# A change to a kernel

A Trainium2 kernel in raw Bass. Each change is traced through the code before it is run; then its result is given, and at the end why.

## The inputs

From the reference program:

~~~python
kernel_name = 'mk_gnn_ffn_d2_gnn_r8_08fe4e'
~~~

The reference program's inputs, by name, type and shape:

~~~text
x: float32 [6250, 256]
src: int32 [106250]
dst: int32 [106250]
edge_attr_64: float32 [106250, 64]
edge_weight: float32 [106250]
L0_gnn_W_edge: float32 [64, 256]
L0_gnn_W_rel: float32 [256, 256]
L0_gnn_b_rel: float32 [256]
L0_gnn_W_root: float32 [256, 256]
L0_gnn_gamma: float32 [256]
L0_gnn_beta: float32 [256]
L0_gnn_W_res: float32 [256, 256]
L0_ffn_Wg: float32 [256, 8]
L0_ffn_bg: float32 [8]
L0_ffn_W1: float32 [8, 256, 512]
L0_ffn_b1: float32 [8, 512]
L0_ffn_W2: float32 [8, 512, 256]
L0_ffn_b2: float32 [8, 256]
L1_gnn_W: float32 [256, 256]
L1_gnn_b: float32 [256]
L1_gnn_W1: float32 [256, 256]
L1_gnn_b1: float32 [256]
L1_gnn_W2: float32 [256, 256]
L1_gnn_b2: float32 [256]
L1_ffn_W1: float32 [256, 1024]
L1_ffn_b1: float32 [1024]
L1_ffn_Wg: float32 [1024, 8]
L1_ffn_bg: float32 [8]
L1_ffn_Wd: float32 [8, 1024, 256]
L1_ffn_bd: float32 [8, 256]
~~~

## The kernel

This version passes the check below. Parts that the changes do not touch are left out, as marked.

~~~python
from contextlib import ExitStack
import numpy as np
import concourse.bass as bass
from concourse import mybir
FP32 = mybir.dt.float32
BF16 = mybir.dt.bfloat16
FP16 = mybir.dt.float16
I32 = mybir.dt.int32
I16 = mybir.dt.int16
ALU = mybir.AluOpType
ACT = mybir.ActivationFunctionType
AX = mybir.AxisListType
EngineType = mybir.EngineType
P = 128
D = 256
KD = D // P
NODES = 6250
TILES = -(-NODES // P)
NODES_PAD = TILES * P
SLOTS = TILES + 1
EDGES = 106250
COLS = 832
# ... lines 23 to 26 left out
PAIR = 2
WIDTH = PAIR * P
AHEAD = 8
# ... lines 30 to 33 left out
TAB_NEED, TAB_TILE, TAB_SLOT, TAB_FREE = range(4)
EPS = 1e-5
HALVES = 2
HALF = EDGES_PAD // HALVES
RANK_BLOCKS = 16
# ... lines 39 to 41 left out
SORTS = HALVES * RANK_BLOCKS
UNITS = -(-(RANK_LEN + TILES * (RUN - 1)) // (RUN * P))
# ... lines 44 to 59 left out
GROUP = 7
GROUPS = TILES // GROUP
WIDE = 512
WIDES = -(-NODES_PAD // WIDE)
EXPERTS = 8
TOP0, TOP1 = 2, 1
HID0, HID1 = 512, 1024
CHUNKS0 = -(-((NODES_PAD * TOP0 + EXPERTS * (P - 1)) // P) // 2) * 2
# ... lines 68 to 73 stand in the diff
    return static(i) and i == 0
def pairs(eng, n, body):
    body(0, 0)
    body(1, 1)
    if n >= 4:
        with eng.Fori(1, n // 2) as i:
            body(i * 2, 0)
            body(i * 2 + 1, 1)
    if n % 2:
        body(n - 1, 0)
def unrolled(eng, n, body):
    whole = n // AHEAD
# ... lines 86 to 90 left out
class Core:
    def __init__(self, nc, ctx):
        self.nc, self.ctx, self.live = nc, ctx, []
    def sb(self, ctx, name, shape, dt):
        return ctx.enter_context(self.nc.sbuf_tensor(name, shape, dt))
    def ps(self, ctx, name, shape, dt=FP32):
        return ctx.enter_context(self.nc.psum_tensor(name, shape, dt))
    def sem(self, name):
        s = self.nc.alloc_semaphore(name=name)
        self.live.append(s)
        return s
# ... lines 102 to 105 left out
    def dram(self, name, shape, dt):
        return self.nc.dram_tensor(name, shape, dt, kind="Internal").ap()
# ... lines 108 to 113 left out
def tiles_view(a):
    return a.rearrange("(g a p) d -> g p a d", a=GROUP, p=P)
# ... lines 116 to 123 left out
def old(t, k):
    return not static(t) or t >= k
# ... lines 126 to 133 left out
def straight(eng, n, depth, body):
    for s in range(n + depth - 1):
        body(At(s, s % SLOT, None, n))
# ... lines 137 to 143 stand in the diff
        passed = c.sem(name + "_passed")
        loaded = [c.sem(f"{name}_loaded{u}") for u in range(2)]
        if ys is not None:
            r = c.sb(ctx, name + "_r", [P, 2, top, GROUP, D], FP32)
            z = c.sb(ctx, name + "_z", [P, 2, GROUP, D], FP32)
            at = c.sb(ctx, name + "_at", [P, 2, GROUP, top], I32)
            got = [c.sem(f"{name}_got{u}") for u in range(2)]
            stored = [c.sem(f"{name}_stored{u}") for u in range(2)]
# ... lines 152 to 158 stand in the diff
                y = c.sb(ctx, name + "_y", [P, 2, GROUP, D], FP32)
                turns = [range(a, min(a + 2, GROUP)) for a in range(0, GROUP, 2)]
                pt = [c.ps(ctx, f"{name}_pt{b}", [P, 2, KD, P]) for b in range(len(turns))]
# ... lines 162 to 176 left out
        block = ctx.enter_context(nc.Block())
        if beside is not None:
            beside(block)
        @block.sync
        def _(sp):
            def body(g, u):
# ... lines 183 to 190 stand in the diff
                    if old(g, 2):
                        pool.wait_ge(added, g - 1)
                    pool.tensor_copy(at[:, u], place[:, bass.ds(g * GROUP, GROUP)]).then_inc(staged, 1)
                    pool.wait_ge(staged, g + 1)
                    pool.sem_inc(passed, 1)
                    for t in range(GROUP):
                        for k in range(top):
                            pool.indirect_dma_start(
                                out=r[:, u, k, t], out_offset=None, in_=ys,
                                in_offset=bass.IndirectOffsetOnAxis(ap=at[:, u, t, k:k + 1], axis=0)).then_inc(got[u], 16)
                pairs(pool, GROUPS, body)
        @block.vector
        def _(dve):
            def body(g, u):
                if ys is not None:
                    dve.wait_ge(got[u], (g // 2) * per + per)
                    r0 = r[:, u, 0]
                    if prob is None:
                        nc.vector.tensor_tensor(r0, r0, r[:, u, 1], ALU.add).then_inc(partly, 1)
                    else:
                        nc.vector.tensor_tensor(r0, r0, prob[:, bass.ds(g * GROUP, GROUP)].unsqueeze(2).broadcast_to([P, GROUP, D]),
                                                ALU.mult).then_inc(partly, 1)
                    dve.wait_ge(partly, g + 1)
                    dve.wait_ge(loaded[u], (g // 2) * 16 + 16)
                    if old(g, 2):
                        dve.wait_ge(stored[u], (g // 2) * 16)
                        if norm is not None:
                            dve.wait_ge(normed, g - 1)
                    nc.vector.tensor_tensor(z[:, u], r0, x[:, u], ALU.add).then_inc(added, 1)
                    dve.wait_ge(added, g + 1)
                    rows = z
                else:
                    dve.wait_ge(loaded[u], (g // 2) * 16 + 16)
# ... lines 224 to 232 left out
                dve.sem_inc(passed, 1)
# ... lines 234 to 239 left out
                if row_scale is not None:
                    nc.vector.tensor_tensor(rs[:, u], rs[:, u], row_scale[:, bass.ds(g * GROUP, GROUP)],
                                            ALU.mult).then_inc(inverse, 1)
# ... lines 243 to 254 left out
        def _(act):
            def put(dst, g, tile, u, sem):
                act.dma_start(tiles_view(dst)[bass.ds(g, 1)].rearrange("o p a d -> p (o a) d"), tile[:, u]).then_inc(sem[u], 16)
            def body(g, u):
# ... lines 259 to 266 left out
                nc.scalar.activation(sd[:, u], mv[:, u, :, 1], ACT.Sqrt, bias=eps[:, 0:1]).then_inc(root, 1)
# ... lines 268 to 275 left out
                if old(g, 2):
                    act.wait_ge(turned_out[u], (g // 2) * 16)
                    act.sem_inc(passed, 1)
                for b, tiles in enumerate(turns):
                    act.wait_ge(turned, g * len(turns) + (b + 1))
                    act.sem_inc(passed, 1)
                    nc.scalar.activation(tt[:, u, :, tiles[0] * P:(tiles[-1] + 1) * P].rearrange("p k (a n) -> p a k n", n=P),
                                         pt[b][:, 0:len(tiles)], ACT.Copy).then_inc(copied, 1)
                act.wait_ge(copied, g * len(turns) + len(turns))
                act.sem_inc(passed, 1)
# ... lines 286 to 297 left out
            def _(pe):
                def body(g, u):
                    pe.wait_ge(normed, g + 1)
                    for b, tiles in enumerate(turns):
                        if old(g, 1):
                            pe.wait_ge(copied, g * len(turns) + (b + 1 - len(turns)))
                        for a in tiles:
                            for k in range(KD):
                                last = nc.tensor.transpose(pt[b][:, a % 2, k], y[:, u, a, k * P:(k + 1) * P], ident[:])
                        last.then_inc(turned, 1)
                pairs(pe, GROUPS, body)
@phase
def finish_graph(c, name, x_in, h_t, scale, shift, xn_t, w_res, ident, mv, x_out, beside=None):
    nc = c.nc
    with ExitStack() as ctx:
        x = c.sb(ctx, name + "_x", [P, SLOT, D], FP32)
# ... lines 314 to 318 left out
        po = [c.ps(ctx, f"{name}_po{u}", [P, KD, P]) for u in range(2)]
        loaded = [c.sem(f"{name}_loaded{u}") for u in range(SLOT)]
        stored = [c.sem(f"{name}_stored{u}") for u in range(SLOT)]
# ... lines 322 to 327 left out
        passed = c.sem(name + "_passed")
        block = ctx.enter_context(nc.Block())
# ... lines 330 to 332 left out
        def _(sp):
            def body(at):
                if now := at(0):
                    t, v, i = now
                    if old(t, SLOT):
                        sp.wait_ge(added, t - (SLOT - 1))
                    sp.dma_start(x[:, v], tile_rows(x_in, t)).then_inc(loaded[v], 16)
            pipeline(sp, TILES, 1, body)
# ... lines 341 to 412 left out
        x = c.sb(ctx, name + "_x", [P, SLOT, D], FP32)
# ... lines 414 to 423 left out
        po = [c.ps(ctx, f"{name}_po{u}", [P, 512]) for u in range(2)]
        pz = [c.ps(ctx, f"{name}_pz{u}", [P, KD, P]) for u in range(2)]
        loaded = [c.sem(f"{name}_loaded{u}") for u in range(SLOT)]
        stored = [c.sem(f"{name}_stored{u}") for u in range(SLOT)]
# ... lines 428 to 436 left out
        biased = c.sem(name + "_biased")
        added = c.sem(name + "_added")
        stats = c.sem(name + "_stats")
        passed = c.sem(name + "_passed")
        block = ctx.enter_context(nc.Block())
        @block.sync
        def _(sp):
            def body(at):
                if now := at(0):
                    t, v, i = now
                    if old(t, SLOT):
                        sp.wait_ge(biased, t - (SLOT - 1))
                    sp.dma_start(x[:, v], tile_rows(x_in, t)).then_inc(loaded[v], 16)
                if now := at(4):
                    t, v, i = now
                    sp.wait_ge(added, t + 1)
                    sp.dma_start(tile_rows(x_out, t), y[:, v]).then_inc(stored[v], 16)
            straight(sp, TILES, 5, body)
            for v in range(SLOT):
                sp.wait_ge(stored[v], 16 * ((TILES + SLOT - 1 - v) // SLOT))
# ... lines 457 to 500 left out
        def _(act):
            act.wait_ge(w_merged, 1)
            act.sem_inc(passed, 1)
            def body(at):
                if now := at(1):
                    t, v, i = now
                    act.wait_ge(second, t + 1)
                    if old(t, SLOT):
                        act.wait_ge(third, t - (SLOT - 1))
                    for m in range(KD):
                        last = nc.scalar.activation(h[:, v, m], pb[v % 2][:, m], ACT.Relu, bias=b_both[:, m:m + 1])
                    last.then_inc(relued, 1)
            straight(act, TILES, 2, body)
# ... lines 514 to 557 left out
def gate_pass(c, name, x_in, mv, eps, xn, scores, ident, wg, bg_row, w1=None, b1=None, beside=None):
# ... lines 559 to 562 left out
        x = c.sb(ctx, name + "_x", [P, SLOT, D], FP32)
# ... lines 564 to 574 left out
        loaded = [c.sem(f"{name}_loaded{u}") for u in range(SLOT)]
        stored = [c.sem(f"{name}_stored{u}") for u in range(SLOT)]
# ... lines 577 to 582 left out
        kept = c.sem(name + "_kept")
        passed = c.sem(name + "_passed")
        block = ctx.enter_context(nc.Block())
# ... lines 586 to 589 left out
            def body(at):
                if now := at(0):
                    t, v, i = now
                    if old(t, SLOT):
                        sp.wait_ge(normed, t - (SLOT - 1))
                    sp.dma_start(x[:, v], tile_rows(x_in, t)).then_inc(loaded[v], 16)
                if now := at(2):
                    t, v, i = now
                    sp.wait_ge(normed, t + 1)
                    sp.dma_start(tile_rows(xn, t), y[:, v]).then_inc(stored[v], 16)
# ... lines 600 to 681 left out
    def __init__(self, c, name, items, after=None):
        self.items, self.sem, self.after = items, c.nc.alloc_semaphore(name=name + "_fetched"), after
    def start(self, block):
        @block.sync
        def _(sp):
            if self.after is not None:
                sp.wait_ge(*self.after)
            for tile, src in self.items:
                sp.dma_start(tile, src).then_inc(self.sem, 16)
    def finish(self, block):
        @block.scalar
        def _(act):
            act.wait_ge(self.sem, 16 * len(self.items))
# ... lines 695 to 707 left out
        parts = c.sb(ctx, "ids_parts", [P, 4, COLS], I32)
        ew = c.sb(ctx, "ids_ew", [P, 3, COLS], FP32)
        loaded = c.sem("ids_loaded")
# ... lines 711 to 716 left out
        stored = c.sem("ids_stored")
        block = ctx.enter_context(nc.Block())
        @block.sync
        def _(sp):
            sp.dma_start(cols[:, 0], src_cols).then_inc(loaded_cols, 16)
            sp.dma_start(s_i[:], src_flat.rearrange("(p j) -> p j", p=P)).then_inc(loaded, 16)
            sp.dma_start(ew[:, 0], ew_cols).then_inc(loaded_ew, 16)
            sp.wait_ge(made, 1)
            sp.dma_start(ids_src.rearrange("(p j) -> p j", p=P), t_b[:]).then_inc(stored, 16)
            sp.wait_ge(shifted, 2)
            sp.dma_start(rec0.rearrange("(p j) w -> p (j w)", p=P), r0[:].rearrange("p j w -> p (j w)")).then_inc(stored, 16)
            sp.wait_ge(stored, 32)
        @block.scalar
        def _(act):
            act.dma_start(cols[:, 1], dst_cols).then_inc(loaded_cols, 16)
            act.dma_start(d_i[:], dst_flat.rearrange("(p j) -> p j", p=P)).then_inc(loaded, 16)
# ... lines 733 to 763 left out
    def __init__(self, c, ctx, name, consts, tab, lent=None):
        self.bucket, self.steps, self.ones, self.tab = consts["bucket"], consts["steps"], consts["ones"], tab
# ... lines 766 to 802 left out
        self.flat, self.at = flat, 0
# ... lines 804 to 808 left out
class Counts:
    BLOCK = RANK_COLS
    def __init__(self, c, ctx, carve, dst_flat, dst_tiles, src_tiles, pieces, deg_in, consts, tab, unsorted, src_part):
        self.c, self.dst_flat, self.consts, self.unsorted, self.src_part = c, dst_flat, consts, unsorted, src_part
        self.tiles, self.pieces, self.deg_in = (dst_tiles, src_tiles), pieces, deg_in
# ... lines 814 to 827 left out
    def beside(self, block):
        c, nc, consts = self.c, self.c.nc, self.consts
        K, B = RANK_BLOCKS, self.BLOCK
        ids, tile_ids, falls, hit, pc = self.ids, self.tile_ids, self.falls, self.hit, self.pc
        loaded = c.sem("ct_loaded")
        set_up = c.sem("ct_set_up")
        hits = c.sem("ct_hits")
        counted = c.sem("ct_counted")
# ... lines 836 to 857 left out
            nc.vector.tensor_copy(self.tile_of[:], consts["iota"][:, 0:BUCKETS].unsqueeze(2).broadcast_to([P, BUCKETS, B]))
# ... lines 859 to 904 left out
            nc.tensor.matmul(self.pt[0][0:1, 1:2], self.most[:], consts["ones"][:, 0:1], start=True, stop=True)
            pe.wait_ge(small_done, 1)
            nc.tensor.matmul(self.pt[0][:, 0:1], consts["before"][:], self.cnt[:], start=True, stop=True).then_inc(product, 1)
# ... lines 908 to 914 left out
        at = c.sb(ctx, name + "_attr", [PAIR * ATTR, P], FP32)
        rows = c.sb(ctx, name + "_rows", [P, PAIR, D], FP32)
# ... lines 917 to 928 left out
        passed = c.sem(name + "_passed")
        block = ctx.enter_context(nc.Block())
# ... lines 931 to 941 left out
        def _(sp):
            def body(n):
                sp.wait_ge(added, n * GROUPS + 1)
                sp.dma_start(rb[:].rearrange("p k w -> p (k w)"),
                             rec.rearrange("(q k) w -> q (k w)", k=PAIR)[bass.ds(n * P, P), :]).then_inc(got_rec, 16)
                sp.dma_start(at[:], attr_pairs[:, bass.ds(n * P, P)]).then_inc(got_at, 16)
            general(EngineType.SP, sp, body)
        @block.gpsimd
        def _(pool):
            def body(n):
                pool.wait_ge(got_rec, n * 16 + 16)
                pool.sem_inc(passed, 1)
                for k in range(PAIR):
                    pool.indirect_dma_start(out=rows[:, k], out_offset=None, in_=table,
                                            in_offset=bass.IndirectOffsetOnAxis(ap=rb[:, k, 0:1], axis=0)).then_inc(got_rows, 16)
            general(EngineType.Pool, pool, body)
# ... lines 958 to 996 left out
class EdgeSort:
    SLOTS = PERIOD * (RANK_BLOCKS + 1) + 1
    def __init__(self, c, ctx, name, ids, consts, pieces, part, sorted_, dest, tab, zero_fill):
        K = RANK_BLOCKS
        self.c, self.consts, self.pieces, self.part, self.sorted_, self.dest, self.zero_fill = c, consts, pieces, part, sorted_, dest, zero_fill
# ... lines 1002 to 1004 left out
        self.run = c.sb(ctx, name + "_run", [P, HALF_LEN], FP16)
        self.reached_run = c.sb(ctx, name + "_reached_run", [P, 1], FP32)
        self.place = c.sb(ctx, name + "_place", [P, 2, HALF_LEN], FP16)
        self.halves = c.sb(ctx, name + "_halves", [P, HALVES], FP16)
        self.runs_i = c.sb(ctx, name + "_runs_i", [P, 2, K], I32)
        self.runs = c.sb(ctx, name + "_runs", [P, K], FP32)
# ... lines 1011 to 1030 left out
        self.py = c.ps(ctx, name + "_py", [P, 512])
# ... lines 1032 to 1036 left out
        self.loaded = [c.sem(f"{name}_loaded{u}") for u in range(2)]
# ... lines 1038 to 1052 left out
        self.kept = c.sem(name + "_kept")
# ... lines 1054 to 1062 left out
        nc, K, consts = self.c.nc, RANK_BLOCKS, self.consts
        runs, first, end, tot, px, py = self.runs, self.first, self.end, self.tot, self.px, self.py
# ... lines 1065 to 1069 left out
        nc.vector.tensor_copy(self.high_of[:], consts["iota"][:, 0:HIGH].unsqueeze(2).broadcast_to([P, HIGH, TWICE]))
        nc.vector.tensor_copy(self.halves[:], consts["halves"][:]).then_inc(self.set_up, 1)
# ... lines 1072 to 1084 left out
        then(nc.vector.tensor_tensor_scan(end[:, 3], consts["ones"][:, 0:K], end[:, 2], tot[:, 1:2], ALU.mult, ALU.add))
# ... lines 1086 to 1089 left out
            nc.vector.tensor_scalar(self.leap[:, :, h], px[:, 0:K], consts["halves"][:, h:h + 1], None, ALU.mult)
# ... lines 1091 to 1094 left out
        nc, K, consts = self.c.nc, RANK_BLOCKS, self.consts
# ... lines 1096 to 1098 left out
        nc.tensor.matmul(self.py[:, 0:1], consts["before"][:], self.tot[:, 0:1], start=True, stop=True).then_inc(self.product, 1)
# ... lines 1100 to 1112 left out
        nc.vector.tensor_scalar(self.hit[:], self.ids_b[:, v], self.consts["bucket"][:, 0:1], None, ALU.is_equal).then_inc(self.hits, 1)
# ... lines 1114 to 1117 left out
        nc.vector.tensor_tensor_scan(self.run[:], self.consts["ones"][:, 0:1].broadcast_to([P, HALF_LEN]), self.hit[:], start[:, 0:1], ALU.mult, ALU.add).then_inc(self.scanned, 1)
# ... lines 1119 to 1181 left out
        whole = self.pick_lo[:, v].rearrange("p c n -> p (c n)")
# ... lines 1183 to 1200 left out
        self.c.nc.vector.tensor_scalar(self.reach[:], self.consts["iota"][:, 0:UNITS * P], self.first[:, k:k + 1], None,
                                       ALU.is_ge).then_inc(self.reached, 1)
# ... lines 1203 to 1212 left out
        at = self.px[:, 64:64 + UNITS * 2 * HALVES].rearrange("p (j h) -> p h j", h=2 * HALVES)
# ... lines 1214 to 1229 left out
    def tensor_slot(self, pe, n):
        k, r = divmod(n, PERIOD)
        K = RANK_BLOCKS
# ... lines 1233 to 1240 left out
    def scalar_slot(self, act, n):
        k, r = divmod(n, PERIOD)
        K = RANK_BLOCKS
# ... lines 1244 to 1277 left out
def aggregate_edges(c, name, table, rec, rec_words, blocks, steps, tab, node_ids, agg, attr_pairs=None, w_edge=None, beside=None, sort=None):
    nc = c.nc
    U = AHEAD
# ... lines 1281 to 1283 left out
        rows = c.sb(ctx, name + "_rows", [P, U, PAIR, D], FP32)
# ... lines 1285 to 1301 left out
        passed = c.sem(name + "_passed")
# ... lines 1303 to 1329 left out
            def body(g0, i, us):
                for u in us:
                    if not opening(i):
                        if u % 4 == 0:
                            free = numbers(EngineType.SP, TAB_FREE, g0 + u, min(4, us[-1] + 1 - u), 1, steps)
                        sp.wait_ge(summed, free[u % 4] & (1024 - 1))
                    sp.dma_start(rb[:, u].rearrange("p k w -> p (k w)"), rec_pairs[bass.ds((g0 + u) * P, P), :]).then_inc(got_rec[u], 16)
                    if u >= LANDING:
                        landing(u - LANDING, i)
                    elif not opening(i):
                        landing(u - LANDING + U, i - 1)
# ... lines 1341 to 1346 left out
                def body(s0, i, us):
                    for u in us:
                        if u % 4 == 0:
                            need = numbers(EngineType.Activation, TAB_NEED, s0 + u, min(4, us[-1] + 1 - u), 1, blocks)
                        after(act, summed, s0 + u, U)
                        act.dma_start(at[:, u], attr_pairs[:, bass.ds(need[u % 4] * P - P, P)]).then_inc(got_at[u], 16)
                        if (n := slot_after(u, i)) is not None:
                            sort.scalar_slot(act, n)
# ... lines 1355 to 1361 left out
        def _(pool):
            row_word = 0 if with_attr else 1
            def body(g0, i, us):
                for u in us:
                    pool.wait_ge(got_rec[u], i * 16 + 16)
                    pool.sem_inc(passed, 1)
                    for k in range(PAIR):
                        pool.indirect_dma_start(
                            out=rows[:, u, k], out_offset=None, in_=table,
                            in_offset=bass.IndirectOffsetOnAxis(ap=rb[:, u, k, row_word:row_word + 1], axis=0),
                        ).then_inc(got_rows[u], 16)
            repeated(pool, blocks, body)
# ... lines 1374 to 1496 left out
        def _(sp):
            for g in range(WIDES):
                n = slice(g * WIDE, g * WIDE + width(g))
                sp.dma_start(xn_t[:, :, n], xnt_in[:, :, n]).then_inc(got_xn[g], 16)
# ... lines 1501 to 1525 left out
        def _(act):
            for g in range(WIDES):
                act.wait_ge(multiplied, g + 1)
                for m in range(KD):
                    nc.scalar.activation(agg_t[:, m, g * WIDE:g * WIDE + width(g)], ph[g % 2][m][:, 0:width(g)], ACT.Relu,
                                         bias=b_rel[:, m:m + 1]).then_inc(relued, 1)
            act.wait_ge(small, 1)
            nc.scalar.activation(sd[:], mv[:, :, 1], ACT.Sqrt, bias=eps[:, 0:1]).then_inc(root, 1)
# ... lines 1534 to 1588 left out
class Degrees:
# ... lines 1590 to 1603 left out
    def beside(self, block):
# ... lines 1605 to 1652 left out
        def _(act):
            act.wait_ge(small, 4)
            nc.scalar.activation(self.sd[:], self.deg[:, 3], ACT.Sqrt).then_inc(root, 1)
            act.wait_ge(small, 7)
            act.dma_start(self.dinv_row.rearrange("(t p) -> t p", p=P), self.by_tile[:]).then_inc(stored, 16)
            act.wait_ge(stored, 16)
        @block.tensor
        def _(pe):
            def body(g, u):
                pe.wait_ge(weighted, g + 1)
                for j in range(UNROLL):
                    last = nc.tensor.matmul(self.pd[:, 0:3 * BUCKETS], self.node[:, u, :, j],
                                            self.weighted[:, u, j].rearrange("p f t -> p (f t)"),
                                            start=static(g) and g == 0 and j == 0, stop=False, skip_group_check=True)
                last.then_inc(multiplied, 1)
            pairs(pe, N, body)
            pe.wait_ge(small, 6)
            nc.tensor.transpose(self.pt[0:TILES, 0:P], self.dinv[:], self.ident[:]).then_inc(multiplied, 1)
@phase
def choose(c, name, scores, top, chunks, consts, place, expert, prob=None, beside=None):
    nc = c.nc
    E = EXPERTS
    with ExitStack() as ctx:
# ... lines 1676 to 1698 left out
        def _(act):
            if prob is not None:
                act.wait_ge(done, 2)
                nc.scalar.activation(probs[:, 1], probs[:, 0], ACT.Exp).then_inc(raised, 1)
# ... lines 1703 to 1761 left out
        def _(pe):
            pe.wait_ge(done, (6 if prob is not None else 1) + 3)
            m = mask[:].rearrange("p t e -> p (t e)")
# ... lines 1765 to 1790 stand in the diff
                if old(g, 2):
# ... lines 1792 to 1819 stand in the diff
        po = [c.ps(ctx, f"{name}_po{u}", [P, 512]) for u in range(2)]
        loaded = [c.sem(f"{name}_loaded{u}") for u in range(2)]
        stored = [c.sem(f"{name}_stored{u}") for u in range(2)]
        x_turned = c.sem(name + "_x_turned")
# ... lines 1824 to 1827 left out
        out_done = c.sem(name + "_out_done")
        passed = c.sem(name + "_passed")
# ... lines 1830 to 1843 left out
        def runs(n):
            return not static(n) or 0 <= n < chunks
        def number(eng, n):
            return eng.value_load(expert[0:1, bass.ds(n, 1)], min_val=0, max_val=EXPERTS - 1)
        @block.sync
# ... lines 1849 to 1855 stand in the diff
        def _(pe):
            def body(s, u):
                if runs(s):
                    pe.wait_ge(loaded[u], (s // 2) * 16 + 16)
# ... lines 1860 to 1863 left out
                    last.then_inc(x_turned, 1)
# ... lines 1865 to 1878 left out
                if runs(n):
                    e = number(pe, n)
                    if old(n, 2):
                        pe.wait_ge(out_done, n - 1)
# ... lines 1883 to 1891 left out
        def _(act):
            def body(s, u):
                n, v = s - 1, 1 - u
                if runs(n):
                    for b in range(nh):
                        act.wait_ge(up, n * nh + (b + 1))
                        if old(n, 2) and b == 0:
                            act.wait_ge(down, n - 1)
                        for m in range(b * 4, b * 4 + 4):
                            bias = w_own[:, v, KD * hid + m:KD * hid + m + 1] if own else b1[:, m:m + 1]
# ... lines 1902 to 1914 stand in the diff
                if runs(s):
                    if own:
                        e = number(dve, s)
                        if old(s, 2):
                            dve.wait_ge(active, s * nh + (nh - 2 * nh))
                            dve.sem_inc(passed, 1)
                        nc.vector.tensor_copy(w_own[:, u], w1[:, bass.ds(e, 1)].rearrange("p o n -> p (o n)")).then_inc(fetched, 1)
                    dve.wait_ge(x_turned, s + 1)
# ... lines 1923 to 1925 left out
                n, v = s - 2, u
                if runs(n):
                    e = number(dve, n)
# ... lines 1929 to 1936 stand in the diff
    nc = c.nc
    loaded = c.sem(name + "_loaded")
    with ExitStack() as ctx:
        block = ctx.enter_context(nc.Block())
        @block.sync
        def _(sp):
            for tile, src in items:
                sp.dma_start(tile, src).then_inc(loaded, 16)
            sp.wait_ge(loaded, 16 * len(items))
def const_arrays():
# ... lines 1947 to 1949 left out
    return {
# ... lines 1951 to 1955 left out
        "last_bucket": (tile == TILES)[:, None].astype(f),
        "tile_mask": ((half[:, None] == np.arange(HALVES)[None, :]) & (tile >= 1)[:, None] & (tile <= TILES)[:, None]).astype(f),
        "unit_of": (np.arange(UNITS)[None, :] * P + q[:, None]).astype(f),
# ... lines 1959 to 1964 stand in the diff
    }
def weights_view(w):
    return w.rearrange("(k p) n -> p k n", p=P)
# ... lines 1968 to 1972 left out
def program(nc, a, out):
    with ExitStack() as ctx:
        c = Core(nc, ctx)
        rows = {k: c.dram(k, [NODES_PAD, D], FP32) for k in ("xn0", "x1", "xn1", "x2", "y2", "x3", "xn3")}
        ids_src = c.dram("ids_src", [EDGES_PAD], BF16)
        rec0 = c.dram("rec0", [EDGES_PAD, REC0], I32)
        rec1 = c.dram("rec1", [REC1_ROWS, REC1], I32)
# ... lines 1980 to 1987 stand in the diff
        halves = c.sb(ctx, "halves", [P, HALVES], FP32)
        bucket = c.sb(ctx, "bucket", [P, 1], FP32)
        earlier = c.sb(ctx, "earlier", [P, P], FP32)
        node_ids = c.sb(ctx, "node_ids", [P, NODES_PAD], I16)
        iota = c.sb(ctx, "iota", [P, UNITS * P], FP32)
        dinv = c.sb(ctx, "dinv", [P, TILES], FP32)
        tab = [c.sb(ctx, f"tab{i}", [1, 4, n], I32) for i, n in enumerate((STEPS0, STEPS1))]
        unsorted = c.sb(ctx, "unsorted", [1, 1], I32)
        mv = c.sb(ctx, "mv", [P, TILES, 2], FP32)
# ... lines 1997 to 2002 stand in the diff
        sorted_ = c.sb(ctx, "sorted", [P, SORTS, HIGH, REC1], I32)
        dest = c.sb(ctx, "dest", [P, HALVES, RANK_BLOCKS, UNITS], I32)
        sizes = (("before", P), ("within", P), ("leap", P), ("last_bucket", 1), ("tile_mask", HALVES), ("unit_of", UNITS), ("steps", STEPS1))
        with ExitStack() as ctx_g:
            agg_t = c.sb(ctx_g, "agg_t", [P, KD, NODES_PAD], FP32)
# ... lines 2008 to 2011 left out
            with ExitStack() as ctx_c:
                pieces = c.sb(ctx_c, "pieces", [P, COLS, PIECES], BF16)
                src_part = c.sb(ctx_c, "src_part", [P, RANK_BLOCKS], FP32)
                for k, n in sizes:
                    consts[k] = c.sb(ctx_c, k, [P, n], FP32)
# ... lines 2017 to 2030 stand in the diff
                    src_tiles = c.sb(ctx_o, "src_tiles", [P, COLS], BF16)
                    tile_ids(c, a["src"], a["dst"], ids_src, rec0, pieces, dst_tiles, src_tiles, a["src_cols"], a["dst_cols"], a["ew_cols"])
                    counts = Counts(c, ctx_o, Carve(agg_t[:].rearrange("p k n -> p (k n)")), a["dst"], dst_tiles[:], src_tiles[:], pieces, deg_in, consts, tab[0], unsorted, src_part)
                    def while_norming(block):
                        @block.gpsimd
                        def _(pool):
                            pool.memset(zeros[:], 0.0).then_inc(zeroed, 1)
                        counts.beside(block)
                    rows_pass(c, "ln0", a["x"], norm=(eps, None, rows["xn0"], xnt, ident, None), beside=while_norming)
# ... lines 2040 to 2048 stand in the diff
                                beside=fetch.both, sort=sort)
                c.clear(first)
            scatter = UnitScatter(c, sorted_, dest, rec1)
            xn_t = c.sb(ctx_g, "xn_t", [P, KD, NODES_PAD], FP32)
            aggregate_any_order(c, "eu", rows["xn0"], rec0, unsorted, node_ids, agg_t, a["attr_pairs"], w_edge)
            first_dense(c, agg_t, xn_t, xnt, w["w_rel"], w["w_root"], v["b_rel"], v["gamma"], v["beta"], eps, scale, shift, ident,
                        beside=lambda b: scatter.part(b, "fd", 8))
            finish_graph(c, "o0", a["x"], agg_t, scale, shift, xn_t, w["w_res"], ident, mv, rows["x1"],
                         beside=lambda b: scatter.part(b, "o0", 6))
        with ExitStack() as ctx_f:
            expert = c.sb(ctx_f, "expert0", [1, CHUNKS0], I32)
            scores = c.sb(ctx_f, "scores0", [P, TILES, EXPERTS], FP32)
            gate_pass(c, "g0", rows["x1"], mv, eps, rows["xn1"], scores, ident, wg0, bg0,
                      beside=lambda b: scatter.part(b, "g0", 10))
            w1 = c.sb(ctx_f, "w1_0", [P, EXPERTS, KD * HID0 + HID0 // P], FP32)
            w2 = c.sb(ctx_f, "w2_0", [P, EXPERTS, HID0 // P, D], FP32)
            b2 = c.sb(ctx_f, "b2_0", [P, EXPERTS, D], FP32)
# ... lines 2066 to 2074 left out
                scatter.part(block, "c0", 2)
            choose(c, "c0", scores, TOP0, CHUNKS0, consts, place0, expert, beside=while_choosing)
            with ExitStack() as ctx_d:
                degrees = Degrees(c, ctx_d, deg, dinv, dinv_row, ident, iota)
# ... lines 2079 to 2094 stand in the diff
            dinv_b = c.sb(ctx_g, "dinv_b", [P, NODES_PAD], FP32)
            fetch = Prefetch(c, "l1d", [(w[k][:], weights_view(a["L1_gnn_" + k])) for k in w] + [(v[k][:], a["L1_gnn_" + k]) for k in v]
                             + [(b2[:], row_view(a["L1_gnn_b2"], D)), (dinv_b[:], row_view(dinv_row, NODES_PAD)),
# ... lines 2098 to 2101 left out
        with ExitStack() as ctx_f:
            place = c.sb(ctx_f, "place1", [P, TILES, TOP1], I32)
            prob = c.sb(ctx_f, "prob", [P, TILES], FP32)
            expert = c.sb(ctx_f, "expert1", [1, CHUNKS1], I32)
            scores = c.sb(ctx_f, "scores1", [P, TILES, EXPERTS], FP32)
            w2 = c.sb(ctx_f, "w2_1", [P, EXPERTS, HID1 // P, D], FP32)
            b2 = c.sb(ctx_f, "b2_1", [P, EXPERTS, D], FP32)
# ... lines 2109 to 2141 left out
~~~

## The check

Each version is built for the chip and then run in the instruction-level simulator with its race detector on. The run must end, and the outputs must be finite and agree with the reference within bounds. A version can fail by a data race, a semaphore race, a deadlock, NaN or inf, wrong values, a read of memory that it has not written, or a refusal by the build. The simulator fills memory that was never written with NaN and refuses most reads of bytes that still belong to an earlier tile.

## Change 1, to the kernel above

~~~diff
--- before.py
+++ after.py
@@ -68,6 +68,8 @@
 CHUNKS1 = -(-((NODES_PAD * TOP1 + EXPERTS * (P - 1)) // P) // 2) * 2
 REC0 = 2
 REC1 = 3
+ADDRESSED = D + 4
+WHOLE = 2 * D + 4
 def static(t):
     return isinstance(t, int)
 def opening(i):
@@ -137,7 +139,7 @@
 def tile_rows(a, t):
     return a[bass.ds(t * P, P), :]
 @phase
-def rows_pass(c, name, x_in, ys=None, place=None, top=0, prob=None, x_out=None, norm=None, beside=None):
+def rows_pass(c, name, x_in, ys=None, place=None, top=0, prob=None, x_out=None, norm=None, beside=None, in_order=False):
     nc = c.nc
     with ExitStack() as ctx:
         x = c.sb(ctx, name + "_x", [P, 2, GROUP, D], FP32)
@@ -152,7 +154,7 @@
             staged = c.sem(name + "_staged")
             partly = c.sem(name + "_partly")
             added = c.sem(name + "_added")
-            per = 16 * GROUP * top
+            per = 16 * top if in_order else 16 * GROUP * top
         if norm is not None:
             eps, row_scale, out, turned_t, ident, keep = norm
             if keep is None:
@@ -183,8 +185,11 @@
                 if old(g, 2):
                     sp.wait_ge(normed if ys is None else added, g - 1)
                 sp.dma_start(x[:, u], tiles_view(x_in)[bass.ds(g, 1)].rearrange("o p a d -> p (o a) d")).then_inc(loaded[u], 16)
+                if in_order:
+                    for k in range(top):
+                        sp.dma_start(r[:, u, k], tiles_view(ys[k])[bass.ds(g, 1)].rearrange("o p a d -> p (o a) d")).then_inc(got[u], 16)
             pairs(sp, GROUPS, body)
-        if ys is not None:
+        if ys is not None and not in_order:
             @block.gpsimd
             def _(pool):
                 def body(g, u):
@@ -1765,26 +1770,48 @@
             nc.tensor.matmul(pk[:, 0:TILES * E], consts["earlier"][:], m, start=True, stop=True)
             nc.tensor.matmul(pn[:, 0:TILES * E], consts["ones"][:], m, start=True, stop=True).then_inc(counted, 1)
 @phase
-def dispatch(c, name, xn, place, top, xs, beside=None):
+def dispatch(c, name, xn, place, top, xs, beside=None, rows_id=None, x_rows=None, prob=None):
     nc = c.nc
     with ExitStack() as ctx:
-        x = c.sb(ctx, name + "_x", [P, 2, GROUP, D], FP32)
+        width = xs.shape[1]
+        sources = top if rows_id is not None else 1
+        x = c.sb(ctx, name + "_x", [P, 2, sources, GROUP, width], FP32)
         at = c.sb(ctx, name + "_at", [P, 2, GROUP, top], I32)
         loaded = [c.sem(f"{name}_loaded{u}") for u in range(2)]
         gone = [c.sem(f"{name}_gone{u}") for u in range(2)]
         staged = c.sem(name + "_staged")
+        addressed = c.sem(name + "_addressed")
         passed = c.sem(name + "_passed")
         block = ctx.enter_context(nc.Block())
         if beside is not None:
             beside(block)
         per = 16 * GROUP * top
+        parts = [(xn, k, 0) for k in range(sources)] + ([(x_rows, 0, D)] if x_rows is not None else [])
         @block.sync
         def _(sp):
             def body(g, u):
                 if not (static(g) and g < 2):
                     sp.wait_ge(gone[u], (g // 2) * per)
-                sp.dma_start(x[:, u], tiles_view(xn)[bass.ds(g, 1)].rearrange("o p a d -> p (o a) d")).then_inc(loaded[u], 16)
+                for rows, k, at_word in parts:
+                    sp.dma_start(x[:, u, k, :, at_word:at_word + D],
+                                 tiles_view(rows)[bass.ds(g, 1)].rearrange("o p a d -> p (o a) d")).then_inc(loaded[u], 16)
             pairs(sp, GROUPS, body)
+        if rows_id is not None:
+            @block.vector
+            def _(dve):
+                def body(g, u):
+                    if not (static(g) and g < 2):
+                        dve.wait_ge(gone[u], (g // 2) * per)
+                    tiles = bass.ds(g * GROUP, GROUP)
+                    word = width - 4
+                    if prob is not None:
+                        nc.vector.tensor_copy(x[:, u, 0, :, word + 1], prob[:, tiles])
+                    for k in range(sources):
+                        last = nc.vector.tensor_copy(x[:, u, k, :, word].bitcast(I32), rows_id[:, tiles, k])
+                    last.then_inc(addressed, 1)
+                nc.vector.memset(x[:, :, :, :, width - 4:], 0.0).then_inc(addressed, 1)
+                dve.wait_ge(addressed, 1)
+                pairs(dve, GROUPS, body)
         @block.gpsimd
         def _(pool):
             def body(g, u):
@@ -1792,28 +1819,41 @@
                     pool.wait_ge(gone[u], (g // 2) * per)
                     pool.sem_inc(passed, 1)
                 pool.tensor_copy(at[:, u], place[:, bass.ds(g * GROUP, GROUP)]).then_inc(staged, 1)
-                pool.wait_ge(loaded[u], (g // 2) * 16 + 16)
+                pool.wait_ge(loaded[u], ((g // 2) * 16 + 16) * len(parts))
                 pool.sem_inc(passed, 1)
+                if rows_id is not None:
+                    pool.wait_ge(addressed, g + 2)
+                    pool.sem_inc(passed, 1)
                 pool.wait_ge(staged, g + 1)
                 pool.sem_inc(passed, 1)
                 for t in range(GROUP):
                     for k in range(top):
                         pool.indirect_dma_start(
                             out=xs, out_offset=bass.IndirectOffsetOnAxis(ap=at[:, u, t, k:k + 1], axis=0),
-                            in_=x[:, u, t], in_offset=None).then_inc(gone[u], 16)
+                            in_=x[:, u, k if sources > 1 else 0, t], in_offset=None).then_inc(gone[u], 16)
             pairs(pool, GROUPS, body)
             pool.wait_ge(gone[0], per * ((GROUPS + 1) // 2))
             pool.wait_ge(gone[1], per * (GROUPS // 2))
 @phase
-def experts(c, name, xs, ys, chunks, expert, ident, hid, w1, b1, w2, b2, beside=None):
+def experts(c, name, xs, ys, chunks, expert, ident, hid, w1, b1, w2, b2, beside=None, last_row=None):
     nc = c.nc
     nh = hid // 512
     kh = hid // P
     own = b1 is None
     with ExitStack() as ctx:
-        x = c.sb(ctx, name + "_x", [P, 2, D], FP32)
+        width = xs.shape[1]
+        addressed, whole = width >= ADDRESSED, width == WHOLE
+        x = c.sb(ctx, name + "_x", [P, 2, width], FP32)
         x_t = c.sb(ctx, name + "_xt", [P, 2, KD, P], FP32)
         h_t = c.sb(ctx, name + "_ht", [P, 2, kh, P], FP32)
+        if addressed:
+            rows_at = c.sb(ctx, name + "_rows_at", [P, chunks], I32)
+            at = c.sb(ctx, name + "_at", [P, 2, 1], I32)
+            noted = c.sem(name + "_noted")
+            staged = c.sem(name + "_staged")
+        if whole:
+            kept = c.sb(ctx, name + "_kept", [P, 2, D + 4], FP32)
+            biased = c.sem(name + "_biased")
         y = c.sb(ctx, name + "_y", [P, 2, D], FP32)
         px = [c.ps(ctx, f"{name}_px{u}", [P, KD, P]) for u in range(2)]
         ph = [[c.ps(ctx, f"{name}_ph{u}{b}", [P, 4, P]) for b in range(nh)] for u in range(2)]
@@ -1849,7 +1889,9 @@
         def _(sp):
             def body(n, u):
                 if old(n, 2):
-                    sp.wait_ge(x_turned, n - 1)
+                    sp.wait_ge(noted if addressed else x_turned, n - 1)
+                    if addressed:
+                        sp.wait_ge(x_turned, n - 1)
                 sp.dma_start(x[:, u], xs[bass.ds(n * P, P), :]).then_inc(loaded[u], 16)
             pairs(sp, chunks, body)
         @block.tensor
@@ -1902,13 +1944,31 @@
                             last = nc.scalar.activation(h_t[:, v, m], ph[v][b][:, m % 4], ACT.Gelu, bias=bias)
                         last.then_inc(active, 1)
                 n, v = s - 2, u
-                if runs(n):
+                if runs(n) and not addressed:
                     act.wait_ge(out_done, n + 1)
                     act.sem_inc(passed, 1)
                     act.dma_start(ys[bass.ds(n * P, P), :], y[:, v]).then_inc(stored[v], 16)
             stages(act, body)
-            for v in range(2):
-                act.wait_ge(stored[v], 16 * (chunks // 2))
+            if not addressed:
+                for v in range(2):
+                    act.wait_ge(stored[v], 16 * (chunks // 2))
+        if addressed:
+            @block.gpsimd
+            def _(pool):
+                def body(n, u):
+                    pool.wait_ge(out_done, n + 1)
+                    pool.sem_inc(passed, 1)
+                    if old(n, 2):
+                        pool.wait_ge(stored[u], (n // 2) * 16)
+                        pool.sem_inc(passed, 1)
+                    pool.tensor_copy(at[:, u], rows_at[:, bass.ds(n, 1)]).then_inc(staged, 1)
+                    pool.wait_ge(staged, n + 1)
+                    pool.sem_inc(passed, 1)
+                    pool.indirect_dma_start(out=ys, out_offset=bass.IndirectOffsetOnAxis(ap=at[:, u, 0:1], axis=0),
+                                            in_=y[:, u], in_offset=None).then_inc(stored[u], 16)
+                pairs(pool, chunks, body)
+                for v in range(2):
+                    pool.wait_ge(stored[v], 16 * (chunks // 2))
         @block.vector
         def _(dve):
             def body(s, u):
@@ -1929,8 +1989,25 @@
                     dve.wait_ge(down, n + 1)
                     if old(n, 2):
                         dve.wait_ge(stored[v], (n // 2) * 16)
-                    nc.vector.tensor_tensor(y[:, v], po[v][:, 0:D], b2[:, bass.ds(e, 1)].rearrange("p o n -> p (o n)"),
-                                            ALU.add).then_inc(out_done, 1)
+                    with_bias = nc.vector.tensor_tensor(y[:, v], po[v][:, 0:D], b2[:, bass.ds(e, 1)].rearrange("p o n -> p (o n)"), ALU.add)
+                    if whole:
+                        with_bias.then_inc(biased, 1)
+                        dve.wait_ge(biased, n + 1)
+                        dve.wait_ge(noted, n + 1)
+                        nc.vector.scalar_tensor_tensor(y[:, v], y[:, v], kept[:, v, D + 1:D + 2], kept[:, v, 0:D],
+                                                       ALU.mult, ALU.add).then_inc(out_done, 1)
+                    else:
+                        with_bias.then_inc(out_done, 1)
+                if runs(s) and addressed:
+                    dve.wait_ge(loaded[u], (s // 2) * 16 + 16)
+                    code = x[:, u, width - 4:width - 3].bitcast(I32)
+                    if whole:
+                        if old(s, 2):
+                            dve.wait_ge(out_done, s - 1)
+                        nc.vector.tensor_copy(kept[:, u], x[:, u, D:])
+                        nc.vector.tensor_scalar(rows_at[:, bass.ds(s, 1)], code, -1, last_row, ALU.mult, ALU.add).then_inc(noted, 1)
+                    else:
+                        nc.vector.tensor_copy(rows_at[:, bass.ds(s, 1)], code).then_inc(noted, 1)
             stages(dve, body)
 @phase
 def load_all(c, name, items):
@@ -1959,6 +2036,7 @@
         "steps": np.arange(STEPS1, dtype=f)[None, :],
         "node_ids": np.arange(NODES_PAD, dtype=np.int16)[None, :],
         "iota": np.arange(UNITS * P, dtype=f)[None, :],
+        "rows_id": (1 + np.arange(TOP0)[None, None, :] * NODES_PAD + np.arange(TILES)[None, :, None] * P + q[:, None, None]).astype(np.int32),
         "earlier": (q[:, None] < q[None, :]).astype(f),
         "ident": np.eye(P, dtype=f),
         "halves": (half[:, None] == np.arange(HALVES)[None, :]).astype(f),
@@ -1980,8 +2058,8 @@
         xnt = c.dram("xnt", [P, KD, NODES_PAD], FP32)
         deg_in = c.dram("deg_in", [P, DEG_LEN], BF16)
         dinv_row = c.dram("dinv_row", [NODES_PAD], FP32)
-        xs = [c.dram(f"xs{i}", [n * P, D], FP32) for i, n in enumerate((CHUNKS0, CHUNKS1))]
-        ys = [c.dram(f"ys{i}", [n * P, D], FP32) for i, n in enumerate((CHUNKS0, CHUNKS1))]
+        xs = [c.dram("xs0", [CHUNKS0 * P, ADDRESSED], FP32), c.dram("xs1", [CHUNKS1 * P, D], FP32)]
+        ys = [c.dram("ys0", [1 + TOP0 * NODES_PAD, D], FP32), c.dram("ys1", [CHUNKS1 * P, D], FP32)]
         ident = c.sb(ctx, "ident", [P, P], FP32)
         eps = c.sb(ctx, "eps", [P, 1], FP32)
         ones = c.sb(ctx, "ones", [P, P], FP32)
@@ -1997,6 +2075,7 @@
         w_edge = c.sb(ctx, "w_edge", [PAIR * ATTR, D], FP32)
         wg0 = c.sb(ctx, "wg0", [P, KD, EXPERTS], FP32)
         bg0 = c.sb(ctx, "bg0", [P, EXPERTS], FP32)
+        rows_id = c.sb(ctx, "rows_id", [P, TILES, TOP0], I32)
         place0 = c.sb(ctx, "place0", [P, TILES, TOP0], I32)
         consts = {"ident": ident, "ones": ones, "halves": halves, "bucket": bucket, "earlier": earlier, "node_ids": node_ids, "iota": iota}
         set_const = c.sem("set_const")
@@ -2017,14 +2096,15 @@
                 widths = {"steps": STEPS1, "node_ids": NODES_PAD, "iota": UNITS * P}
                 names = ("ident", "halves", "bucket", "earlier", "node_ids", "iota") + tuple(k for k, n in sizes)
                 load_all(c, "const", [(w_edge[k * ATTR:(k + 1) * ATTR], a["L0_gnn_W_edge"]) for k in range(PAIR)]
-                         + [(consts[k][:], a[k].broadcast_to([P, widths[k]]) if k in widths else a[k]) for k in names])
+                         + [(consts[k][:], a[k].broadcast_to([P, widths[k]]) if k in widths else a[k]) for k in names]
+                         + [(rows_id[:], a["rows_id"])])
                 with nc.Block() as block:
                     @block.vector
                     def _(dve):
                         nc.vector.memset(ones[:], 1.0).then_inc(set_const, 1)
                         nc.vector.memset(eps[:], EPS).then_inc(set_const, 1)
                         dve.wait_ge(set_const, 2)
-                zeros = c.sb(ctx_c, "zeros", [P, CHUNKS0 * D // 128], FP32)
+                zeros = c.sb(ctx_c, "zeros", [P, WHOLE // 2], FP32)
                 zeroed = c.sem("fill_zeroed")
                 with ExitStack() as ctx_o:
                     dst_tiles = c.sb(ctx_o, "dst_tiles", [P, COLS], BF16)
@@ -2040,9 +2120,9 @@
                 fetch = Prefetch(c, "l0d", [(w[k][:], weights_view(a["L0_gnn_W" + k[1:]])) for k in w]
                                  + [(v[k][:], a["L0_gnn_" + k]) for k in v]
                                  + [(wg0[:], weights_view(a["L0_ffn_Wg"])), (bg0[:], row_view(a["L0_ffn_bg"], EXPERTS))])
-                zero_fill = [(x.rearrange("(p r) d -> p (r d)", p=P)[:, j * n * D // 32:(j + 1) * n * D // 32].rearrange("p (i m) -> p i m", i=4),
-                              zeros[:, 0:n * D // 128].unsqueeze(1).broadcast_to([P, 4, n * D // 128]))
-                             for x, n in zip(xs, (CHUNKS0, CHUNKS1)) for j in range(32)]
+                zero_fill = [(x.rearrange("(p r) d -> p (r d)", p=P)[:, 2 * j * x.shape[1]:2 * (j + 1) * x.shape[1]].rearrange("p (i m) -> p i m", i=4),
+                              zeros[:, 0:x.shape[1] // 2].unsqueeze(1).broadcast_to([P, 4, x.shape[1] // 2]))
+                             for x, n in zip(xs, (CHUNKS0, CHUNKS1)) for j in range(n // 2)]
                 first = len(c.live)
                 sort = EdgeSort(c, ctx_c, "so", ids_src, consts, pieces, src_part, sorted_, dest, tab[1], zero_fill)
                 aggregate_edges(c, "e0", rows["xn0"], rec0, REC0, BLOCKS0, STEPS0, tab[0], node_ids, agg_t, a["attr_pairs"], w_edge,
@@ -2079,16 +2159,17 @@
                 def while_dispatching(block):
                     fetch.finish(block)
                     degrees.beside(block)
-                dispatch(c, "d0", rows["xn1"], place0, TOP0, xs[0], beside=while_dispatching)
-            experts(c, "x0", xs[0], ys[0], CHUNKS0, expert, ident, HID0, w1, None, w2, b2,
-                    beside=lambda b: scatter.part(b, "x0", SORTS))
+                dispatch(c, "d0", rows["xn1"], place0, TOP0, xs[0], beside=while_dispatching, rows_id=rows_id)
+            experts(c, "x0", xs[0], ys[0], CHUNKS0, expert, ident, HID0, w1, None, w2, b2)
         w1 = c.sb(ctx, "w1_1", [P, KD, HID1], FP32)
         b1 = c.sb(ctx, "b1_1", [P, HID1 // P], FP32)
         wg = c.sb(ctx, "wg1", [P, HID1 // P, EXPERTS], FP32)
         bg = c.sb(ctx, "bg1", [P, EXPERTS], FP32)
         with ExitStack() as ctx_g:
             agg = c.sb(ctx_g, "agg2", [P, KD, NODES_PAD], FP32)
-            rows_pass(c, "m0", rows["x1"], ys[0], place0, TOP0, x_out=rows["x2"], norm=(eps, dinv, rows["y2"], None, None, agg))
+            in_order = [ys[0][1 + k * NODES_PAD:1 + (k + 1) * NODES_PAD, :] for k in range(TOP0)]
+            rows_pass(c, "m0", rows["x1"], in_order, None, TOP0, x_out=rows["x2"], norm=(eps, dinv, rows["y2"], None, None, agg), in_order=True,
+                      beside=lambda b: scatter.part(b, "m0", SORTS))
             w = {k: c.sb(ctx_g, "s" + k, [P, KD, D], FP32) for k in ("W", "W1", "W2")}
             v = {k: c.sb(ctx_g, "s" + k, [P, KD], FP32) for k in ("b", "b1")}
             b2 = c.sb(ctx_g, "sb2", [P, D], FP32)
~~~

### Trace

1. Hunks in diff order.
   - Constants `ADDRESSED` = 260 and `WHOLE` = 516.
   - `rows_pass`: `in_order` flag, `per`, SP loads of `r` on `got[u]`, Pool gather block dropped.
   - `dispatch`: `x` gains `sources` and `width`, a new vector block, semaphore `addressed`, new Pool waits.
   - `experts`: `x` is `width` wide; `rows_at`, `at`, `noted`, `staged` are new; the store moves from ScalarE to a Pool scatter; a `whole` branch appears.
   - Constant `rows_id`, wider `xs0`, `ys0` of 1 + 2·NODES_PAD rows, smaller `zero_fill` pieces for `xs0`, `zeros` resized.
   - `scatter.part(…, SORTS)` moves from x0 to m0.

2. Sizes. TILES = 49, NODES_PAD = 6272, GROUP = GROUPS = 7. CHUNKS0: 13560 // 128 = 105, rounded to 106. CHUNKS1 = 56. `ys0` has 12545 rows. `rows_id` spans 1 to 1 + 6272 + 6271 = 12544, the last legal row.

3. Does `rows_pass` m0 count correctly? SP issues two DMAs of 16 per group, `per` = 32. g=0 waits `got[0]` ≥ 32; g=2 waits 64; g=6 waits 3·32+32 = 128 after four visits. Reuse of `r[:, u]` at g=2 waits `added` ≥ 1. That add is behind `partly`, which read `r[:, 0, 1]`, so both halves are free. Group g+2's increments start only after group g's `got` wait was met, so a partial count cannot pass. The source view is 6272 rows = 7·7·128. `place` is None, but only the dropped block reads it. Sound.

4. Dispatch d0, SP: `parts` holds (xn,0,0) and (xn,1,0), so two DMAs per group fill words 0..255 of each source. Pool waits `((g // 2) * 16 + 16) * 2`: 32 at g=0, 64 at g=2, 128 at g=6. For d1, `rows_id` is None, width 256, one part, and the old numbers return. `tiles_view(rows)` always receives xn there.

5. Dispatch, VectorE: the memset of words 256..259 increments `addressed` to 1, and the engine waits for 1, which closes write-after-write with the copies. Each group then adds one, on the second copy. Pool waits g+2: 2 at g=0, 8 at g=6, matching 1+7. Before rewriting slot u at g=2 VectorE waits `gone[0]` ≥ 224 = 16·7·2, so the scatters that read the slot have landed. The first copy of each pair has no increment; it is followed by the incrementing copy on a queue the Trainium skill (PSUM page) calls strict FIFO. DMA words and VectorE words are disjoint bytes.

6. Can the new vector block hang behind `degrees.beside`? It is queued after the degrees work. A cycle would need degrees to wait on a dispatch semaphore, and those are created after `degrees` as locals. No cycle.

7. Do the integers survive? The `bitcast(I32)` write makes both sides int32. The Trainium skill's VectorE page has integers converted through fp32, exact below 2^24; 12544 is far below. DMAs move raw bytes. Read back by `code` at words 256:257, the same place (`width - 4`). Words 257..259 were memset, so no unwritten word enters `xs0`.

8. Zero fill. Each partition of `xs0` holds 106·260 words; piece j covers 520 words as 4×130, 53 pieces. `xs1`: 56·256 words, 28 pieces of 512. Coverage is full, and `zeros` (258 words) covers 130 and 128. The list grows from 64 to 81; the lines of `EdgeSort` that hand it out are left out, so whether its slots take 81 cannot be shown.

9. Experts x0, input side. SP for n=2 waits `noted` ≥ 1 and `x_turned` ≥ 1, both about chunk 0. VectorE at s waits `loaded[u]`, copies the code, adds one to `noted`. SP's load of s+2 needs it, while VectorE at s needs PE's transpose of s, whose load needed `noted` ≥ s-1 from body s-2. No deadlock. Last load n=105 waits 104, from chunk 103.

10. Experts, output side. Pool at n waits `out_done` ≥ n+1, raised by VectorE in body s=n+2, after the `rows_at` column n write of body n on the same FIFO engine. So the index exists. `at[:, u]` is reused at n=2 after `stored[0]` ≥ 16. `y[:, v]` is rewritten by VectorE at n=2 after the same count. At n=104, 52·16. End waits are 16·53 on both slots. The removed ScalarE waits concerned only the moved store. `tensor_copy` on Pool touches SBUF only, legal.

11. Who writes `ys0` rows read by m0? Every (p, t, k) is dispatched with its own code, so rows 1..12544 are each written once. Unfilled slots carry code 0 and go to row 0, which m0 skips. Their values are unused.

12. Is row 0 a race? Chunks beyond the used ones are all padding: about 98 chunks carry rows plus one partial per expert, so trailing chunks can both target row 0. Pool holds back only for n-2, so scatters n and n-1 overlap. The Trainium skill's DMA page says duplicate destinations within one scatter leave one writer's data, and DMAs are not ordered by queue. The physical overlap is possible; it would corrupt only a dump row. Whether the detector resolves indirect rows is not decided by printed code; it remains possible for B.

13. Space. Dispatch `x` goes from 14336 to 28·260·4 = 29120 bytes; `rows_id` adds 392 bytes, `zeros` 184, `rows_at` 424. The visible expert weights are 32896 + 32768 + 8192, well below the 208 KiB usable. The total in e0 cannot be formed; growth there is under 1 KiB.

14. Scatter move: `sorted_`, `dest` live in the outer context and `rec1` is DRAM, so contents last to m0. m0's Pool queue is otherwise empty, and nothing printed between x0 and m0 reads `rec1`. The `whole` branch is not entered: widths are 260 and 256.

15. Weighing. Every count closes and every real row has one writer. The riskiest new access is the scatter into `ys0`; for rows 1..12544 unique codes from `rows_id` close it, and row 0 is never read. Left over are the detector's view of row 0 and the unseen distribution of 81 fill pieces. The forecast is a pass.

Verdict before the run: it passes the check (chance of passing: 71 in 100).

### Result

The version failed with a data race.

~~~text
RaceCondition: Single-core race (core 0)
WRITE(ys0) without proper synchronization with prior op WRITE(ys0) that updates x0_stored1 to 816, but this WRITE only waited on x0_stored1 >= 800 since its last clear or decrement (447 increments before that are not counted). Both are SDMA packets (numbered per (queue, engine) ring, over the whole run, in the order their producers registered them): prior is packets on SWDGE queue 0 (qPoolDynamic) engines 8,9,10,11,12,13,14,15 (#1213 on engine 0); current is packets on SWDGE queue 0 (qPoolDynamic) engines 0,1,2,3,4,5,6,7,8,9,10,11,12,13,14,15 (#1214 on engine 0): the two DMAs spray these bytes [cut]
Prior Instruction I-43090 :  PL DMACopy out=[dt.float32@ys0_set:[[256, 12545], [1, 256]]] in=[dt.float32@x0_y_set+256:[[512, 128], [1, 256]], dt.int32@x0_at_set+1:[[2, 128], [1, 1]], R[Pool_last_index_43088]] queue=qPoolDynamic mode=Copy oob_is_err=True cce_op=AluOpType.bypass single_packet=False ant_dge_precooked=False  update:S[x0_stored1]+=16
Current Instruction I-43070 :  PL DMACopy out=[dt.float32@ys0_set:[[256, 12545], [1, 256]]] in=[dt.float32@x0_y_set:[[512, 128], [1, 256]], dt.int32@x0_at_set:[[2, 128], [1, 1]], R[Pool_last_index_43068]] queue=qPoolDynamic mode=Copy oob_is_err=True cce_op=AluOpType.bypass single_packet=False ant_dge_precooked=False  update:S[x0_stored0]+=16
~~~

## Trying a fix

Step 12 found it: scatters n and n-1 both hit row 0 of `ys0`. `x0_stored1` reaching 816 is chunk 101; the current write, chunk 102, knows only 800 (the message is cut afterwards). Pool must wait for scatter n-1's full count before issuing scatter n.

~~~diff
--- before.py
+++ after.py
@@ -1965,4 +1965,7 @@
                     pool.wait_ge(staged, n + 1)
                     pool.sem_inc(passed, 1)
+                    if old(n, 1):
+                        pool.wait_ge(stored[1 - u], (n // 2) * 16 + u * 16)
+                        pool.sem_inc(passed, 1)
                     pool.indirect_dma_start(out=ys, out_offset=bass.IndirectOffsetOnAxis(ap=at[:, u, 0:1], axis=0),
                                             in_=y[:, u], in_offset=None).then_inc(stored[u], 16)
~~~

Chunk 102 now waits `stored[0 + 1]` ≥ 816 and chunk 101 waits `stored[0]` ≥ 816, the counts of the scatters just before them. Each awaited scatter is already issued, so no cycle arises, and no buffer is added. Repeated row 0 inside one scatter was not reported in the earlier partly filled chunks. The main risk is a fault in m0 or later, which the first run never reached. Chance of passing: 85 in 100.

The patched version passed the check.

The pass confirms that ordering each scatter after the one before it removes the reported race. It does not show harm on hardware: the patched version was not run on a chip. The wait also orders chunks without padding, which share no row, so it gives up every overlap of neighbouring scatters. The older `pool.wait_ge(stored[u], (n // 2) * 16)` becomes redundant, since the wait at n-1 already covers scatter n-2. Row 0 can still be repeated inside one scatter, which no wait can order; the patch leaves that as it was.

## Why change 1 failed

The deciding rule is the check's: two DMA writes of the same bytes need an order between them, whether or not anything reads them. Sharing one ring does not supply it, because a write after an earlier write is not ordered there. Before the change `ys[bass.ds(n * P, P), :]` gave each chunk its own rows, so waiting only for chunk n-2, to reuse the slot of `y`, was enough.

On a chip row 0 would hold an unspecified value, but `in_order` starts at row 1, so no result is harmed.

The trace in hindsight. Step 12 found the pair: "Pool holds back only for n-2, so scatters n and n-1 overlap". It then set the overlap aside as "only a dump row" and left it as "possible for B", and step 15 forecast a pass. The unchecked assumption was that a race on unread bytes, or on rows chosen by index, might escape the check, although the stated check counts any data race.

That two neighbouring scatters both name row 0 is also certain, given contiguous chunks per expert (likely: the lines that assign places are left out). 12544 rows with at most 127 padding slots for each of 8 experts fill at most 13560 // 128 = 105 chunks, so chunk 105 of the 106 is all padding. If 105 are used, their 896 padding slots exceed 7·127 = 889, so the last expert's chunk 104 has some; if fewer, chunk 104 is empty. Both then write row 0. Step 12's "about 98 chunks" hid this count. The run met such a pair sooner, at chunks 101 and 102.

Step 11's "Their values are unused" is true, but bears on harm and not on ordering.

To carry over. When a linear store becomes an indirect scatter with a shared dump row, check that no two scatters in flight can name that row; the checker reports the overlapping writes even if the row is never read.
